# Perceiver layer: cross-attention, causal feature-map self-attention and gated feed-forward

A Trainium2 kernel in Tile, and a series of changes to it. Each change is traced through the code, then its result is given.

The kernel normalises 1024 tokens held in `xr`, runs cross-attention over 4096 context rows per batch, then causal self-attention on exponential features, then a gated feed-forward block with integer weights scaled by 1/127. Cross-attention walks 16 units, each one batch and one group of four heads. While `scores` and `product` of a unit run, `fill_in` emits pieces that finish the unit before and prepare the keys, values and maxima of the unit after. TensorE forms the products in PSUM, VectorE and ScalarE evacuate them, GpSimd does some elementwise work, and Tile derives the semaphores and the release of each slot from the tile accesses. All SBUF pools open at one time must share a partition, of which the Trainium skill's SBUF page gives about 208 KiB as usable.

## The inputs

The reference program's inputs, by name, type and shape:

~~~text
x: float32 [4, 256, 256]
ctx_1024: float32 [4, 4096, 256]
L0_xattn_Wq: float32 [256, 256]
L0_xattn_bq: float32 [256]
L0_xattn_Wk: float32 [256, 256]
L0_xattn_bk: float32 [256]
L0_xattn_Wv: float32 [256, 256]
L0_xattn_bv: float32 [256]
L0_xattn_Wh: float32 [256, 256]
L0_xattn_bh: float32 [256]
L0_attn_Wqkv: float32 [256, 768]
L0_attn_bqkv: float32 [768]
L0_attn_Wout: float32 [256, 256]
L0_attn_bout: float32 [256]
L0_attn_omega: float32 [2, 16, 16, 32]
L0_attn_quad_nodes: float32 [2]
L0_attn_quad_weights: float32 [2]
L0_ffn_w_gate: int32 [768, 256]
L0_ffn_w_up: int32 [768, 256]
L0_ffn_w_down: int32 [256, 768]
~~~

## The kernel

This version passes the check below.

~~~python
from contextlib import ExitStack
import numpy as np
import concourse.bass as bass
import concourse.tile as tile
from concourse import mybir
from concourse._compat import with_exitstack
from concourse.masks import make_identity
F32 = mybir.dt.float32
AF = mybir.ActivationFunctionType
ALU = mybir.AluOpType
AX = mybir.AxisListType
PSUM = bass.MemoryType.PSUM
P = 128
B, T, D = 4, 256, 256
S = 4096
H, HD = 16, 16
KC = D // P
NT = B * T // P
NQ = H // 4
CH = 512
NCH = S // CH
KT = CH // P
VW = H * (HD + 1) + 16
R, M = 2, 32
F = R * M
HID = 768
NH = HID // P
LN_EPS = 1e-5
@with_exitstack
def perceiver_layer(
    ctx: ExitStack, tc: tile.TileContext,
    x, ctxT, wqP, bqP, wkP, bkP, wvP, bvP, whT, bh,
    wqkv, bqkv, wout, bout, omega, nodes, weights, w_gate, w_up, w_down,
    out,
):
    nc = tc.nc
    const = ctx.enter_context(tc.tile_pool(name="const", bufs=1))
    def load(src, shape, name, dtype=F32, queue=None, pool=const):
        t = pool.tile(shape, dtype, tag=name, name=name)
        (queue or nc.scalar).dma_start(out=t, in_=src)
        return t
    xr = const.tile([P, NT, D], F32, tag="xr", name="xr")
    for t in range(NT):
        nc.scalar.dma_start(out=xr[:, t, :], in_=x[t * P : (t + 1) * P, :])
    wq_sb = load(wqP, [P, KC, NQ * P], "wq_sb")
    bq_sb = load(bqP, [P, NQ], "bq_sb")
    wk_sb = load(wkP, [P, KC, NQ * P], "wk_sb")
    bk_sb = load(bkP, [P, NQ], "bk_sb")
    wv_sb = load(wvP, [P, KC, VW], "wv_sb")
    bv_sb = load(bvP.partition_broadcast(P), [P, VW], "bv_sb")
    wh_sb = load(whT, [P, KC, D], "wh_sb")
    bh_sb = load(bh.partition_broadcast(P), [P, D], "bh_sb")
    wqkv_sb = load(wqkv, [P, KC, 3 * D], "wqkv_sb")
    bqkv_sb = load(bqkv.partition_broadcast(P), [P, 3 * D], "bqkv_sb")
    om_sb = load(omega, [P, 2, P], "om_sb")
    nod = load(nodes, [P, 1], "nod")
    wei = load(weights, [P, 1], "wei")
    wout_sb = load(wout, [P, KC, D], "wout_sb")
    bout_sb = load(bout.partition_broadcast(P), [P, D], "bout_sb")
    ident = const.tile([P, P], F32, tag="ident", name="ident")
    make_identity(nc, ident)
    eps = const.tile([P, 1], F32, tag="eps", name="eps")
    nc.gpsimd.memset(eps, LN_EPS)
    def layernorm(z, tiles, pool):
        n = len(tiles)
        mv = pool.tile([P, n, 2], F32, tag="ln_mv", name="ln_mv")
        for i, t in enumerate(tiles):
            st = pool.tile([P, 6], F32, tag="ln_st", name="ln_st")
            nc.vector.bn_stats(st, xr[:, t, :])
            nc.vector.bn_aggr(mv[:, i, :], st)
        rs = pool.tile([P, n], F32, tag="ln_rs", name="ln_rs")
        nc.scalar.activation(rs, mv[:, :, 1], AF.Sqrt, bias=eps)
        nc.vector.reciprocal(rs, rs)
        for i, t in enumerate(tiles):
            nc.vector.tensor_scalar(
                z[:, t, :], xr[:, t, :], mv[:, i, 0:1], rs[:, i : i + 1], ALU.subtract, ALU.mult
            )
    def transposed(dst, src, psum, tag):
        n = src.shape[1] // P
        ps = psum.tile([P, n, P], F32, tag=tag, name="tr")
        for k in range(n):
            nc.tensor.transpose(ps[:, k, :], src[:, k * P : (k + 1) * P], ident)
        nc.scalar.copy(dst, ps)
    cross_attention(tc, xr, ctxT, wq_sb, bq_sb, wk_sb, bk_sb, wv_sb, bv_sb, wh_sb, bh_sb,
                    ident, layernorm, transposed)
    late = ctx.enter_context(tc.tile_pool(name="late", bufs=1))
    ints = [
        load(src, shape, name, mybir.dt.int32, nc.sync, late)
        for src, shape, name in (
            (w_gate, [P, KC, HID], "wg_i"), (w_up, [P, KC, HID], "wu_i"), (w_down, [P, NH, D], "wd_i"))
    ]
    work = ctx.enter_context(tc.tile_pool(name="work", bufs=2))
    sq2s = late.tile([P, 1], F32, tag="sq2s", name="sq2s")
    nc.vector.tensor_scalar(sq2s, nod, 0.0, 2.0, ALU.max, ALU.mult)
    nc.scalar.activation(sq2s, sq2s, AF.Sqrt)
    fac = late.tile([P, 1], F32, tag="fac", name="fac")
    nc.vector.tensor_scalar(fac, wei, 0.0, 1.0 / M, ALU.max, ALU.mult)
    mask = late.tile([P, 3, P], F32, tag="mask", name="mask")
    nc.gpsimd.memset(mask, 1.0)
    for i in (0, 2):
        nc.gpsimd.affine_select(
            out=mask[:, i, :], in_=mask[:, i, :], compare_op=ALU.is_ge, fill=0.0, base=0,
            pattern=[[1, P]], channel_multiplier=-1,
        )
    z = late.tile([P, NT, D], F32, tag="z", name="z")
    zT = late.tile([P, KC, B * T], F32, tag="zT", name="zT")
    qkT = late.tile([P, 4, B * T], F32, tag="qkT", name="qkT")
    va = late.tile([P, NT, H, HD + 1], F32, tag="va", name="va")
    nc.gpsimd.memset(va[:, :, :, HD : HD + 1], 1.0)
    qk = late.tile([P, NT, 2 * D], F32, tag="qk", name="qk")
    nrm = late.tile([P, NT, 2 * H], F32, tag="nrm", name="nrm")
    att = late.tile([P, NT, D], F32, tag="att", name="att")
    with tc.tile_pool(name="ps_q", bufs=2, space=PSUM) as ps_q:
        layernorm(z, range(NT), work)
        for t in range(NT):
            ts = slice(t * P, (t + 1) * P)
            transposed(zT[:, :, ts], z[:, t, :], ps_q, "tr")
            pqk = ps_q.tile([P, 2 * D], F32, tag="pqk", name="pqk")
            pv = ps_q.tile([P, D], F32, tag="pv", name="pv")
            for ps, cols in ((pqk, slice(0, 2 * D)), (pv, slice(2 * D, 3 * D))):
                for k in range(KC):
                    nc.tensor.matmul(
                        ps, lhsT=zT[:, k, ts], rhs=wqkv_sb[:, k, cols], start=k == 0, stop=k == KC - 1
                    )
            nc.vector.tensor_tensor(qk[:, t, :], pqk, bqkv_sb[:, : 2 * D], ALU.add)
            nc.vector.tensor_tensor(
                va[:, t, :, :HD], pv.rearrange("p (h d) -> p h d", d=HD),
                bqkv_sb[:, 2 * D :].rearrange("p (h d) -> p h d", d=HD), ALU.add,
            )
            sq = work.tile([P, 2 * D], F32, tag="sq", name="sq")
            nc.gpsimd.tensor_tensor(sq, qk[:, t, :], qk[:, t, :], ALU.mult)
            nc.vector.tensor_reduce(nrm[:, t, :], sq.rearrange("p (h d) -> p h d", d=HD), AX.X, ALU.add)
        nc.scalar.activation(nrm, nrm, AF.Sqrt)
        nc.vector.tensor_scalar(nrm, nrm, 1e-12, None, ALU.max)
        nc.vector.reciprocal(nrm, nrm)
        for t in range(NT):
            qkn = work.tile([P, 2 * D], F32, tag="qkn", name="qkn")
            nc.vector.tensor_tensor(
                qkn.rearrange("p (h d) -> p h d", d=HD),
                qk[:, t, :].rearrange("p (h d) -> p h d", d=HD),
                nrm[:, t, :].unsqueeze(2).to_broadcast([P, 2 * H, HD]), ALU.mult,
            )
            transposed(qkT[:, :, t * P : (t + 1) * P], qkn, ps_q, "tr")
    with tc.tile_pool(name="ps_f", bufs=4, space=PSUM) as ps_f, \
            tc.tile_pool(name="ps_a", bufs=2, space=PSUM) as ps_a, \
            tc.tile_pool(name="ps_o", bufs=2, space=PSUM) as ps_o:
        def features(pair):
            rows = slice(32 * (pair % 4), 32 * (pair % 4) + 32)
            got = []
            for s in range(2):
                f = work.tile([P, B * T], F32, tag=f"f{s}", name=f"f{s}")
                for c in range(B * T // 512):
                    cs = slice(c * 512, (c + 1) * 512)
                    ps = ps_f.tile([P, 512], F32, tag="pf", name="pf")
                    nc.tensor.matmul(
                        ps, lhsT=om_sb[rows, pair // 4, :], rhs=qkT[rows, 2 * s + pair // 4, cs],
                        start=True, stop=True,
                    )
                    nc.vector.tensor_scalar(f[:, cs], ps, sq2s, nod, ALU.mult, ALU.subtract)
                nc.gpsimd.tensor_scalar(f, f, 20.0, -20.0, ALU.min, ALU.max)
                nc.scalar.activation(f, f, AF.Exp)
                if s == 1:
                    nc.vector.tensor_scalar(f, f, fac, None, ALU.mult)
                got.append(f)
            return got
        def attend(pair, qf, kf):
            po = ps_o.tile([P, NT, 2, HD + 1], F32, tag="po", name="po")
            for b in range(B):
                ats = []
                for j in range(2):
                    rows = slice(64 * j, 64 * j + 64)
                    t0 = b * T
                    pa = ps_a.tile([P, 3, P], F32, tag="pa", name="pa")
                    nc.tensor.matmul(
                        pa[:, 0:2, :], lhsT=kf[rows, t0 : t0 + P], rhs=qf[rows, t0 : t0 + T],
                        start=True, stop=True,
                    )
                    nc.tensor.matmul(
                        pa[:, 2, :], lhsT=kf[rows, t0 + P : t0 + T], rhs=qf[rows, t0 + P : t0 + T],
                        start=True, stop=True,
                    )
                    at = work.tile([P, 3, P], F32, tag="at", name="at", bufs=4)
                    nc.vector.tensor_tensor(at, pa, mask, ALU.mult)
                    ats.append(at)
                for j, at in enumerate(ats):
                    h = 2 * pair + j
                    nc.tensor.matmul(
                        po[:, 2 * b, j, :], lhsT=at[:, 0, :], rhs=va[:, 2 * b, h, :], start=True, stop=True
                    )
                    for i in range(2):
                        nc.tensor.matmul(
                            po[:, 2 * b + 1, j, :], lhsT=at[:, 1 + i, :], rhs=va[:, 2 * b + i, h, :],
                            start=i == 0, stop=i == 1,
                        )
            den = work.tile([P, NT, 2], F32, tag="den", name="den")
            nc.vector.tensor_scalar(den, po[:, :, :, HD], 1e-6, None, ALU.max)
            nc.vector.reciprocal(den, den)
            nc.vector.tensor_tensor(
                att[:, :, 2 * pair * HD : 2 * (pair + 1) * HD].rearrange("p t (j d) -> p t j d", d=HD),
                po[:, :, :, :HD], den.unsqueeze(3).to_broadcast([P, NT, 2, HD]), ALU.mult,
            )
        ready = features(0)
        for pair in range(H // 2):
            following = features(pair + 1) if pair + 1 < H // 2 else None
            attend(pair, *ready)
            ready = following
    wg, wu, wd = (
        late.tile(list(w.shape), F32, tag=f"w{i}", name=f"w{i}") for i, w in enumerate(ints)
    )
    for w, w_i in zip((wg, wu, wd), ints):
        nc.vector.tensor_scalar(w, w_i, 1.0 / 127.0, None, ALU.mult)
    with tc.tile_pool(name="ps_t", bufs=1, space=PSUM) as ps_t, \
            tc.tile_pool(name="ps_y", bufs=2, space=PSUM) as ps_y, \
            tc.tile_pool(name="ps_g", bufs=2, space=PSUM) as ps_g:
        for t in range(NT):
            oT = work.tile([P, KC, P], F32, tag="oT", name="oT")
            transposed(oT, att[:, t, :], ps_t, "tr")
            py = ps_y.tile([P, D], F32, tag="py", name="py")
            for k in range(KC):
                nc.tensor.matmul(py, lhsT=oT[:, k, :], rhs=wout_sb[:, k, :], start=k == 0, stop=k == KC - 1)
            y = work.tile([P, D], F32, tag="y", name="y")
            nc.vector.tensor_tensor(y, py, bout_sb, ALU.add)
            nc.gpsimd.tensor_tensor(xr[:, t, :], xr[:, t, :], y, ALU.add)
        for half in range(2):
            tiles = range(half * NT // 2, (half + 1) * NT // 2)
            layernorm(z, tiles, work)
            for t in tiles:
                transposed(zT[:, :, t * P : (t + 1) * P], z[:, t, :], ps_t, "tr")
        for half in range(2):
            tok = slice(half * 512, (half + 1) * 512)
            hT = work.tile([P, NH, 512], F32, tag="hT", name="hT")
            for n in range(NH):
                ns = slice(n * P, (n + 1) * P)
                pg = ps_g.tile([P, 512], F32, tag="pg", name="pg")
                pu = ps_g.tile([P, 512], F32, tag="pu", name="pu")
                for ps, w in ((pg, wg), (pu, wu)):
                    for k in range(KC):
                        nc.tensor.matmul(ps, lhsT=w[:, k, ns], rhs=zT[:, k, tok], start=k == 0, stop=k == KC - 1)
                sg = work.tile([P, 512], F32, tag="sg", name="sg")
                nc.scalar.activation(sg, pg, AF.Silu)
                nc.vector.tensor_tensor(hT[:, n, :], sg, pu, ALU.mult)
            for i in range(4):
                t = half * 4 + i
                pd = ps_y.tile([P, D], F32, tag="py", name="pd")
                for n in range(NH):
                    nc.tensor.matmul(
                        pd, lhsT=hT[:, n, i * P : (i + 1) * P], rhs=wd[:, n, :], start=n == 0, stop=n == NH - 1
                    )
                o = work.tile([P, D], F32, tag="o", name="o")
                nc.vector.tensor_tensor(o, pd, xr[:, t, :], ALU.add)
                nc.sync.dma_start(out=out[t * P : (t + 1) * P, :], in_=o)
def cross_attention(tc, xr, ctxT, wq_sb, bq_sb, wk_sb, bk_sb, wv_sb, bv_sb, wh_sb, bh_sb,
                    ident, layernorm, transposed):
    nc = tc.nc
    with ExitStack() as st:
        big = st.enter_context(tc.tile_pool(name="big", bufs=1))
        cpool = st.enter_context(tc.tile_pool(name="cpool", bufs=10))
        chunks = {}
        def load_ctx(b, which):
            for c in which:
                t = cpool.tile([P, KC, CH], F32, tag="ctx", name="ctx")
                nc.sync.dma_start(out=t, in_=ctxT[b, c])
                chunks[b, c] = t
        load_ctx(0, range(NCH))
        qT = big.tile([P, NQ, B * T], F32, tag="qT", name="qT")
        with tc.tile_pool(name="ln1", bufs=2) as ln1, tc.tile_pool(name="ps_i", bufs=2, space=PSUM) as ps_i:
            z = ln1.tile([P, NT, D], F32, tag="z1", name="z1", bufs=1)
            zT = ln1.tile([P, KC, B * T], F32, tag="zT1", name="zT1", bufs=1)
            layernorm(z, range(NT), ln1)
            for t in range(NT):
                transposed(zT[:, :, t * P : (t + 1) * P], z[:, t, :], ps_i, "tr")
            for c in range(B * T // 512):
                cs = slice(c * 512, (c + 1) * 512)
                for q in range(NQ):
                    ps = ps_i.tile([P, 512], F32, tag="pq", name="pq")
                    for k in range(KC):
                        nc.tensor.matmul(
                            ps, lhsT=wq_sb[:, k, q * P : (q + 1) * P], rhs=zT[:, k, cs],
                            start=k == 0, stop=k == KC - 1,
                        )
                    nc.vector.tensor_scalar(qT[:, q, cs], ps, bq_sb[:, q : q + 1], None, ALU.add)
        kpool = st.enter_context(tc.tile_pool(name="kpool", bufs=2))
        vpool = st.enter_context(tc.tile_pool(name="vpool", bufs=9))
        epool = st.enter_context(tc.tile_pool(name="epool", bufs=2))
        small = st.enter_context(tc.tile_pool(name="small", bufs=2))
        ps_s = st.enter_context(tc.tile_pool(name="ps_s", bufs=2, space=PSUM))
        ps_m = st.enter_context(tc.tile_pool(name="ps_m", bufs=2, space=PSUM))
        ps_v = st.enter_context(tc.tile_pool(name="ps_v", bufs=1, space=PSUM))
        ps_x = st.enter_context(tc.tile_pool(name="ps_x", bufs=1, space=PSUM))
        values = {}
        units = {}
        def prepare(u):
            b, q = divmod(u, NQ)
            kt = kpool.tile([P, S], F32, tag="kt", name="kt")
            mx = small.tile([P, 2, 4, NCH], F32, tag="mx", name="mx")
            neg = small.tile([P, 2, 4, 32], F32, tag="neg", name="neg")
            qa = small.tile([P, T], F32, tag="qa", name="qa")
            units[u] = kt, qa
            nc.gpsimd.memset(neg, 0.0)
            def value(c, i):
                if i == 0:
                    values[b, c] = vpool.tile([P, KT, VW], F32, tag="v", name="v")
                pv = ps_x.tile([P, VW], F32, tag="x", name="pv")
                for k in range(KC):
                    nc.tensor.matmul(
                        pv, lhsT=chunks[b, c][:, k, i * P : (i + 1) * P], rhs=wv_sb[:, k, :],
                        start=k == 0, stop=k == KC - 1,
                    )
                nc.vector.tensor_tensor(values[b, c][:, i, :], pv, bv_sb, ALU.add)
            def key(c):
                pk = ps_x.tile([P, CH], F32, tag="x", name="pk")
                for k in range(KC):
                    nc.tensor.matmul(
                        pk, lhsT=wk_sb[:, k, q * P : (q + 1) * P], rhs=chunks[b, c][:, k, :],
                        start=k == 0, stop=k == KC - 1,
                    )
                nc.scalar.activation(
                    kt[:, c * CH : (c + 1) * CH], pk, AF.Identity, bias=bk_sb[:, q : q + 1]
                )
            def maxima(c, i, j):
                rows = slice(32 * j, 32 * j + 32)
                pm = ps_m.tile([P, CH], F32, tag="pm", name="pm")
                t0 = b * T + i * P
                nc.tensor.matmul(
                    pm, lhsT=qT[rows, q, t0 : t0 + P], rhs=kt[rows, c * CH : (c + 1) * CH],
                    start=True, stop=True,
                )
                nc.vector.tensor_reduce(mx[:, i, j, c : c + 1], pm, AX.X, ALU.max)
            def shift():
                nc.vector.tensor_reduce(neg[:, :, :, 0], mx, AX.X, ALU.max, negate=True)
                pn = ps_x.tile([P, T], F32, tag="x", name="pn")
                for i in range(2):
                    nc.tensor.transpose(
                        pn[:, i * P : (i + 1) * P], neg[:, i].rearrange("p j r -> p (j r)"), ident
                    )
                nc.vector.tensor_tensor(qa, pn, qT[:, q, b * T : (b + 1) * T], ALU.add)
            work = []
            for c in range(NCH):
                work.append(lambda c=c: key(c))
                if q == 0:
                    work += [lambda c=c, i=i: value(c, i) for i in range(KT)]
                if c > 0:
                    work += [lambda c=c, i=i, j=j: maxima(c - 1, i, j) for i in range(2) for j in range(4)]
            work += [lambda i=i, j=j: maxima(NCH - 1, i, j) for i in range(2) for j in range(4)]
            return work + [shift]
        at_rest = big.tile([P, 16], F32, tag="at_rest", name="at_rest")
        nc.vector.tensor_reduce(at_rest, ident.rearrange("p (a r) -> p r a", r=16), AX.X, ALU.add)
        at_row = big.tile([P, 8], F32, tag="at_row", name="at_row")
        nc.vector.tensor_reduce(at_row, ident.rearrange("p (a r) -> p a r", r=16), AX.X, ALU.add)
        rows_of = {}
        def finish(u, av):
            b, q = divmod(u, NQ)
            if q % 2 == 0:
                rows_of[b] = small.tile([P, KC, 2, 4, 2, 8], F32, tag="oT1", name="oT1")
            oT = rows_of[b]
            on = small.tile([P, 2, 4, HD], F32, tag="on", name="on")
            apart = [small.tile([P, 4, 16, HD], F32, tag="apart", name="apart") for _ in range(2)]
            def normalise():
                pt = ps_x.tile([P, 2, 4, 32], F32, tag="x", name="pt")
                for i in range(2):
                    nc.tensor.transpose(
                        pt[:, i].rearrange("p j r -> p (j r)"), av[:, i * P : (i + 1) * P], ident
                    )
                rd = small.tile([P, 2, 4], F32, tag="rd", name="rd")
                nc.vector.reciprocal(rd, pt[:, :, :, HD])
                nc.vector.tensor_tensor(
                    on, pt[:, :, :, :HD], rd.unsqueeze(3).to_broadcast([P, 2, 4, HD]), ALU.mult
                )
                for i in range(2):
                    for j in range(4):
                        nc.gpsimd.tensor_tensor(
                            apart[i][:, j], on[:, i, j, :].unsqueeze(1).to_broadcast([P, 16, HD]),
                            at_rest.unsqueeze(2).to_broadcast([P, 16, HD]), ALU.mult,
                        )
            def regroup():
                pr = ps_x.tile([P, KC, 4, 2, 8], F32, tag="x", name="pr")
                for i in range(2):
                    for j in range(4):
                        for k in range(KC):
                            nc.tensor.matmul(
                                pr[:, k, j, i, :],
                                lhsT=apart[i][:, j, 8 * k : 8 * k + 8, :].rearrange("p r d -> p (r d)"),
                                rhs=at_row, start=True, stop=True,
                            )
                nc.vector.tensor_copy(oT[:, :, q % 2], pr)
            def project():
                t = 2 * b + q // 2
                py = ps_x.tile([P, D], F32, tag="x", name="py1")
                for k in range(KC):
                    nc.tensor.matmul(
                        py, lhsT=oT[:, k].rearrange("p g j i a -> p (g j i a)"), rhs=wh_sb[:, k, :],
                        start=k == 0, stop=k == KC - 1,
                    )
                y = small.tile([P, D], F32, tag="y1", name="y1")
                nc.vector.tensor_tensor(y, py, bh_sb, ALU.add)
                nc.gpsimd.tensor_tensor(xr[:, t, :], xr[:, t, :], y, ALU.add)
            return [normalise, regroup] + ([project] if q % 2 == 1 else [])
        for piece in prepare(0):
            piece()
        after = []
        for u in range(B * NQ):
            b, q = divmod(u, NQ)
            if b + 1 < B and q >= 2:
                load_ctx(b + 1, range(0, 2) if q == 2 else range(2, NCH))
            kt, qa = units.pop(u)
            fill = after + (prepare(u + 1) if u + 1 < B * NQ else [])
            n_steps = S // (2 * P)
            slots, done, step = 2 * (n_steps - 2), 0, 0
            def fill_in():
                nonlocal done, step
                step += 1
                while done < len(fill) and done * slots < step * len(fill):
                    fill[done]()
                    done += 1
            pav = ps_v.tile([P, T], F32, tag="pav", name="pav")
            def scores(n):
                es = []
                for g in range(2):
                    ps = ps_s.tile([P, 2, 2, T], F32, tag="ps", name="ps")
                    for i in range(2):
                        for j in range(2):
                            rows = slice(32 * (2 * g + j), 32 * (2 * g + j) + 32)
                            ks = slice((2 * n + i) * P, (2 * n + i + 1) * P)
                            nc.tensor.matmul(
                                ps[:, j, i, :], lhsT=kt[rows, ks], rhs=qa[rows, :], start=True, stop=True
                            )
                    e = epool.tile([P, 2, 2, T], F32, tag=f"e{g}", name=f"e{g}")
                    nc.scalar.activation(e, ps, AF.Exp, scale=0.25)
                    es.append(e)
                    fill_in()
                return es
            def product(n, es):
                for i in range(2):
                    t = 2 * n + i
                    v = values[b, t // KT]
                    for h in range(4):
                        c0 = (4 * q + h) * (HD + 1)
                        nc.tensor.matmul(
                            pav[32 * h : 32 * h + 32, :], lhsT=v[:, t % KT, c0 : c0 + 32],
                            rhs=es[h // 2][:, h % 2, i, :], start=t == 0, stop=t == S // P - 1,
                        )
            es = scores(0)
            for n in range(n_steps):
                following = scores(n + 1) if n + 1 < n_steps else None
                product(n, es)
                es = following
            av = small.tile([P, T], F32, tag="av", name="av")
            nc.vector.tensor_copy(av, pav)
            after = finish(u, av)
        for piece in after:
            piece()
def _heads_apart(w, ones):
    out = np.zeros((H, 32) + w.shape[1:], w.dtype)
    out[:, 1 : 1 + HD] = w.reshape((H, HD) + w.shape[1:])
    if ones:
        out[:, 0] = 1
    return out.reshape((H * 32,) + w.shape[1:])
def _rows(w):
    return w.reshape(-1, P, w.shape[-1]).transpose(1, 0, 2)
def _laid_out(x, ctx_1024, p):
    f32 = np.float32
    wv = np.zeros((VW, D), f32)
    bv = np.zeros((VW,), f32)
    wv[: H * (HD + 1)].reshape(H, HD + 1, D)[:, :HD] = p["xattn_Wv"].reshape(H, HD, D)
    bv[: H * (HD + 1)].reshape(H, HD + 1)[:, :HD] = p["xattn_bv"].reshape(H, HD)
    bv[: H * (HD + 1)].reshape(H, HD + 1)[:, HD] = 1
    om = np.zeros((2, 4, 2, HD, 2, R, M), f32)
    by_head = p["attn_omega"].transpose(1, 2, 0, 3).reshape(2, 4, 2, HD, R, M)
    for j in range(2):
        om[:, :, j, :, j] = by_head[:, :, j]
    per_feature = lambda v: np.tile(np.repeat(v, M), 2).reshape(P, 1)
    return {
        "x": x.reshape(B * T, D),
        "ctxT": ctx_1024.reshape(B, NCH, CH, KC, P).transpose(0, 1, 4, 3, 2),
        "wqP": _rows(_heads_apart(p["xattn_Wq"], False).T),
        "bqP": _heads_apart(p["xattn_bq"], False).reshape(NQ, P).T,
        "wkP": _rows(_heads_apart(p["xattn_Wk"], False).T),
        "bkP": _heads_apart(p["xattn_bk"], True).reshape(NQ, P).T,
        "wvP": _rows(wv.T),
        "bvP": bv,
        "whT": _rows(p["xattn_Wh"].T),
        "bh": p["xattn_bh"],
        "wqkv": _rows(p["attn_Wqkv"]),
        "bqkv": p["attn_bqkv"],
        "wout": _rows(p["attn_Wout"]),
        "bout": p["attn_bout"],
        "omega": om.reshape(2, P, P).transpose(1, 0, 2),
        "nodes": per_feature(p["attn_quad_nodes"]),
        "weights": per_feature(p["attn_quad_weights"]),
        "w_gate": _rows(p["ffn_w_gate"].T),
        "w_up": _rows(p["ffn_w_up"].T),
        "w_down": _rows(p["ffn_w_down"].T),
    }
def kernel(**inputs):
    import concourse.bacc as _bacc
    from concourse.bass_utils import run_bass_kernel_spmd as _run
    params = {k[3:]: np.asarray(v) for k, v in inputs.items() if k.startswith("L0_")}
    laid_out = _laid_out(np.asarray(inputs["x"]), np.asarray(inputs["ctx_1024"]), params)
    nc = _bacc.Bacc("TRN2", target_bir_lowering=False, num_devices=1)
    arrays, args = {}, []
    for name, a in laid_out.items():
        a = np.ascontiguousarray(a)
        arrays[f"in_{name}_dram"] = a
        args.append(
            nc.dram_tensor(f"in_{name}_dram", a.shape, mybir.dt.from_np(a.dtype), kind="ExternalInput").ap()
        )
    out = nc.dram_tensor("out_0_dram", (B * T, D), F32, kind="ExternalOutput").ap()
    with tile.TileContext(nc) as tc:
        perceiver_layer(tc, *args, out)
    r = _run(nc, [arrays], core_ids=[0])
    return r.results[0]["out_0_dram"].reshape(B, T, D)
~~~

## The check

Each version is built for the chip and then run in the instruction-level simulator with its race detector on. The run must end, and the outputs must be finite and agree with the reference within bounds. A version can fail by a data race (a PSUM bank conflict among them), a semaphore race, a deadlock, NaN or inf, wrong values, a read of memory that it has not written, or a refusal by the build. The simulator fills memory that was never written with NaN and refuses most reads of bytes that still belong to an earlier tile. Tile gives a tile its slot at its first write; tiles of one tag take their slots in the order in which the code first writes them, while other ready work may be reordered; a deadlock over slots is found when the kernel is built.

## Change 1, to the kernel above

~~~diff
--- before.py
+++ after.py
@@ -50,13 +50,6 @@
     bv_sb = load(bvP.partition_broadcast(P), [P, VW], "bv_sb")
     wh_sb = load(whT, [P, KC, D], "wh_sb")
     bh_sb = load(bh.partition_broadcast(P), [P, D], "bh_sb")
-    wqkv_sb = load(wqkv, [P, KC, 3 * D], "wqkv_sb")
-    bqkv_sb = load(bqkv.partition_broadcast(P), [P, 3 * D], "bqkv_sb")
-    om_sb = load(omega, [P, 2, P], "om_sb")
-    nod = load(nodes, [P, 1], "nod")
-    wei = load(weights, [P, 1], "wei")
-    wout_sb = load(wout, [P, KC, D], "wout_sb")
-    bout_sb = load(bout.partition_broadcast(P), [P, D], "bout_sb")
     ident = const.tile([P, P], F32, tag="ident", name="ident")
     make_identity(nc, ident)
     eps = const.tile([P, 1], F32, tag="eps", name="eps")
@@ -84,6 +77,13 @@
     cross_attention(tc, xr, ctxT, wq_sb, bq_sb, wk_sb, bk_sb, wv_sb, bv_sb, wh_sb, bh_sb,
                     ident, layernorm, transposed)
     late = ctx.enter_context(tc.tile_pool(name="late", bufs=1))
+    wqkv_sb = load(wqkv, [P, KC, 3 * D], "wqkv_sb", queue=nc.sync, pool=late)
+    bqkv_sb = load(bqkv.partition_broadcast(P), [P, 3 * D], "bqkv_sb", queue=nc.sync, pool=late)
+    om_sb = load(omega, [P, 2, P], "om_sb", queue=nc.sync, pool=late)
+    nod = load(nodes, [P, 1], "nod", queue=nc.sync, pool=late)
+    wei = load(weights, [P, 1], "wei", queue=nc.sync, pool=late)
+    wout_sb = load(wout, [P, KC, D], "wout_sb", queue=nc.sync, pool=late)
+    bout_sb = load(bout.partition_broadcast(P), [P, D], "bout_sb", queue=nc.sync, pool=late)
     ints = [
         load(src, shape, name, mybir.dt.int32, nc.sync, late)
         for src, shape, name in (
@@ -255,6 +255,10 @@
     with ExitStack() as st:
         big = st.enter_context(tc.tile_pool(name="big", bufs=1))
         cpool = st.enter_context(tc.tile_pool(name="cpool", bufs=10))
+        kpool = st.enter_context(tc.tile_pool(name="kpool", bufs=2))
+        vpool = st.enter_context(tc.tile_pool(name="vpool", bufs=9))
+        epool = st.enter_context(tc.tile_pool(name="epool", bufs=2))
+        small = st.enter_context(tc.tile_pool(name="small", bufs=2))
         chunks = {}
         def load_ctx(b, which):
             for c in which:
@@ -263,10 +267,10 @@
                 chunks[b, c] = t
         load_ctx(0, range(NCH))
         qT = big.tile([P, NQ, B * T], F32, tag="qT", name="qT")
-        with tc.tile_pool(name="ln1", bufs=2) as ln1, tc.tile_pool(name="ps_i", bufs=2, space=PSUM) as ps_i:
-            z = ln1.tile([P, NT, D], F32, tag="z1", name="z1", bufs=1)
-            zT = ln1.tile([P, KC, B * T], F32, tag="zT1", name="zT1", bufs=1)
-            layernorm(z, range(NT), ln1)
+        with tc.tile_pool(name="ln1", bufs=1) as ln1, tc.tile_pool(name="ps_i", bufs=2, space=PSUM) as ps_i:
+            z = ln1.tile([P, NT, D], F32, tag="z1", name="z1")
+            zT = ln1.tile([P, KC, B * T], F32, tag="zT1", name="zT1")
+            layernorm(z, range(NT), small)
             for t in range(NT):
                 transposed(zT[:, :, t * P : (t + 1) * P], z[:, t, :], ps_i, "tr")
             for c in range(B * T // 512):
@@ -279,10 +283,6 @@
                             start=k == 0, stop=k == KC - 1,
                         )
                     nc.vector.tensor_scalar(qT[:, q, cs], ps, bq_sb[:, q : q + 1], None, ALU.add)
-        kpool = st.enter_context(tc.tile_pool(name="kpool", bufs=2))
-        vpool = st.enter_context(tc.tile_pool(name="vpool", bufs=9))
-        epool = st.enter_context(tc.tile_pool(name="epool", bufs=2))
-        small = st.enter_context(tc.tile_pool(name="small", bufs=2))
         ps_s = st.enter_context(tc.tile_pool(name="ps_s", bufs=2, space=PSUM))
         ps_m = st.enter_context(tc.tile_pool(name="ps_m", bufs=2, space=PSUM))
         ps_v = st.enter_context(tc.tile_pool(name="ps_v", bufs=1, space=PSUM))
~~~

The change moves seven self-attention loads from const to late on the sync queue, opens kpool, vpool, epool and small before ln1, and draws the first layernorm's tiles from small. Two things are to be checked: whether const, big, cpool, kpool, vpool, epool, small and ln1 fit in a partition together, and whether the late loads land only after earlier tiles' bytes are released and before their readers.

With seven loads moved out, `const` holds `xr` at 8 KiB, `wq_sb` and `wk_sb` at 4 each and smaller tiles, 23.0 KiB in all. `big` takes 16.1, `cpool` 10 × 4 = 40, `kpool` 2 × 16 = 32, `vpool` 9 × 4.5 = 40.5 and `epool` 16. `small` takes 19.8, which includes two slots each of `ln_mv`, `ln_st` and `ln_rs`. `z1` and `zT1` add 8 each in `ln1`. The sum is 203.4 KiB, inside the usable 208.

`late` opens after `cross_attention` returns, when its `ExitStack` has closed its own pools; `const` stays open. A DMA into a `late` tile waits for the release of earlier tiles in its bytes, and a release depends on every accessor of its tile. The readers, from `wqkv_sb[:, k, cols]` to `bout_sb`, access the loaded tiles themselves, so each waits for the full completion of its DMA.

In that phase `late` holds 116.1 KiB, `work` 64.4 and `const` 23.0. They total 203.5 KiB, so both phases have room.

Verdict: it passes the check.

Result: the version passed the check.

## Change 2, on top of change 1

~~~diff
--- before.py
+++ after.py
@@ -50,6 +50,13 @@
     bv_sb = load(bvP.partition_broadcast(P), [P, VW], "bv_sb")
     wh_sb = load(whT, [P, KC, D], "wh_sb")
     bh_sb = load(bh.partition_broadcast(P), [P, D], "bh_sb")
+    wqkv_sb = load(wqkv, [P, KC, 3 * D], "wqkv_sb")
+    bqkv_sb = load(bqkv.partition_broadcast(P), [P, 3 * D], "bqkv_sb")
+    om_sb = load(omega, [P, 2, P], "om_sb")
+    nod = load(nodes, [P, 1], "nod")
+    wei = load(weights, [P, 1], "wei")
+    wout_sb = load(wout, [P, KC, D], "wout_sb")
+    bout_sb = load(bout.partition_broadcast(P), [P, D], "bout_sb")
     ident = const.tile([P, P], F32, tag="ident", name="ident")
     make_identity(nc, ident)
     eps = const.tile([P, 1], F32, tag="eps", name="eps")
~~~

The change restores the seven self-attention loads into const on the scalar queue, while the later loads of the same names into late stay. Two things are to be checked: whether every self-attention read uses a fully loaded copy of its weights, and whether const with both copies' space fits a partition beside the cross-attention pools and ln1, and later beside late and work.

After `cross_attention` returns, `wqkv_sb = load(wqkv, [P, KC, 3 * D], "wqkv_sb", queue=nc.sync, pool=late)` and the six lines below it rebind all seven names. The self-attention readers stand below these lines, so each accesses the `late` tile and waits for that tile's DMA. Every read therefore uses loaded data, and the first place holds.

The copies in `const` still own bytes: `wqkv_sb` 6 KiB, `bqkv_sb` 3, `wout_sb` 2, `om_sb` and `bout_sb` 1 each, plus two 32-byte columns. They bring `const` to 36.0 KiB. When `ln1` opens, `big` at 16.1, `cpool` 40, `kpool` 32, `vpool` 40.5, `epool` 16 and `small` 19.8 are open as well, 200.4 KiB in all. `z1` and `zT1` need 8 each, which makes 216.4 against about 208 usable.

A second fault follows: `const` 36.0, `late` 116.1 and `work` 64.4 make 216.5 KiB. Both later pools open only after `cross_attention`, so `ln1` is the pool that first finds no room.

Verdict: the build refuses it.

Result: the version was refused by the build.

~~~text
ValueError: Not enough space for pool "ln1" with 16 kb per partition, max_allocated=0 in MemoryType.SB. There was 7.40625 kb per partition left
  Pool allocated at kernel.py:277
  line 516, in kernel: perceiver_layer(tc, *args, out)
~~~

## Change 3, on top of change 1

~~~diff
--- before.py
+++ after.py
@@ -267,10 +267,10 @@
                 chunks[b, c] = t
         load_ctx(0, range(NCH))
         qT = big.tile([P, NQ, B * T], F32, tag="qT", name="qT")
-        with tc.tile_pool(name="ln1", bufs=1) as ln1, tc.tile_pool(name="ps_i", bufs=2, space=PSUM) as ps_i:
-            z = ln1.tile([P, NT, D], F32, tag="z1", name="z1")
-            zT = ln1.tile([P, KC, B * T], F32, tag="zT1", name="zT1")
-            layernorm(z, range(NT), small)
+        with tc.tile_pool(name="ln1", bufs=2) as ln1, tc.tile_pool(name="ps_i", bufs=2, space=PSUM) as ps_i:
+            z = ln1.tile([P, NT, D], F32, tag="z1", name="z1", bufs=1)
+            zT = ln1.tile([P, KC, B * T], F32, tag="zT1", name="zT1", bufs=1)
+            layernorm(z, range(NT), ln1)
             for t in range(NT):
                 transposed(zT[:, :, t * P : (t + 1) * P], z[:, t, :], ps_i, "tr")
             for c in range(B * T // 512):
~~~

The change takes the first layernorm's ln_mv, ln_st and ln_rs from ln1 instead of small, with ln1 at two buffers and z1 and zT1 held at one. Two things are to be checked: whether ln1 with these tiles fits a partition beside const and the already open cross-attention pools, and whether every tile of ln1 has its last reader before its bytes are reused.

`ln1` holds `z1` and `zT1` at one slot of 8 KiB each. `ln_mv`, `ln_st` and `ln_rs` have two slots each at 64, 32 and 32 bytes, 256 bytes together. `const` is 23.0 KiB, `big` 16.1, `cpool` 40, `kpool` 32, `vpool` 40.5, `epool` 16, and `small` without these tiles 19.6. With `ln1` the sum is 203.4 KiB, inside the usable 208.

The eight `ln_st` tiles share two slots, and each is read by `nc.vector.bn_aggr(mv[:, i, :], st)` before its slot goes to the `bn_stats` two iterations on. `ln_mv` and `ln_rs` are one tile each, last read by the `tensor_scalar` that writes `z[:, t, :]`. The transposes read `z1`, and the `wq_sb` matmuls read `zT1` up to `c` = 1, `q` = 3.

`ln1` then closes. The SBUF pools opened next are `late` and `work`, after `cross_attention`. A first write into them waits for the releases of earlier tiles in those bytes, and each release depends on all of its tile's accessors, so every reader of `ln1` precedes the reuse.

Verdict: it passes the check.

Result: the version passed the check.

## Change 4, to the kernel above

~~~diff
--- before.py
+++ after.py
@@ -255,6 +255,10 @@
     with ExitStack() as st:
         big = st.enter_context(tc.tile_pool(name="big", bufs=1))
         cpool = st.enter_context(tc.tile_pool(name="cpool", bufs=10))
+        kpool = st.enter_context(tc.tile_pool(name="kpool", bufs=2))
+        vpool = st.enter_context(tc.tile_pool(name="vpool", bufs=9))
+        epool = st.enter_context(tc.tile_pool(name="epool", bufs=2))
+        small = st.enter_context(tc.tile_pool(name="small", bufs=2))
         chunks = {}
         def load_ctx(b, which):
             for c in which:
@@ -405,7 +409,7 @@
             kt, qa = units.pop(u)
             fill = after + (prepare(u + 1) if u + 1 < B * NQ else [])
             n_steps = S // (2 * P)
-            slots, done, step = 2 * (n_steps - 2), 0, 0
+            slots, done, step = 4 * (n_steps - 2), 0, 0
             def fill_in():
                 nonlocal done, step
                 step += 1
@@ -439,6 +443,7 @@
                             pav[32 * h : 32 * h + 32, :], lhsT=v[:, t % KT, c0 : c0 + 32],
                             rhs=es[h // 2][:, h % 2, i, :], start=t == 0, stop=t == S // P - 1,
                         )
+                    fill_in()
             es = scores(0)
             for n in range(n_steps):
                 following = scores(n + 1) if n + 1 < n_steps else None
~~~

The change opens kpool, vpool, epool and small a second time, ahead of ln1, and spreads the fill pieces over added fill_in calls in product with slots doubled. Two things are to be checked: whether all pools open at once, both sets included, fit a partition beside const, and whether every piece of fill is emitted before the next unit reads kt, qa and values.

Between the two openings of the four pools, tiles come from `cpool`, `big`, `ln1` and `ps_i`. `prepare`, `scores` and `finish` run below the second openings, which rebind the names. A pool's bytes are its tags' slots, so the first set takes none. With `ln1` open, `const` 36.0, `big` 16.1, `cpool` 40 and `ln1` 16.3 make 108.4 KiB. After `ln1` closes, the second set adds 32 + 40.5 + 16 + 19.6 to the remaining 92.1, giving 200.2 of 208.

`n_steps` is 16 and `slots` 56. `scores` and `product` each call `fill_in` twice and each run 16 times: 64 calls. At `step` 56, `done * slots < step * len(fill)` reduces to `done < len(fill)`, so the loop empties the list. That is the second call in `scores(14)`, before the next unit's `units.pop(u)`.

The added pieces fall between matmuls that accumulate in `pav`. The Trainium skill's PSUM page confines a first matmul's clearing to its own 2 KiB bank. The pieces write `ps_x` and `ps_m`, in other banks, so the sums in `pav` stand.

Verdict: it passes the check.

Result: the version passed the check.

## Change 5, to the kernel above

~~~diff
--- before.py
+++ after.py
@@ -84,6 +84,13 @@
     cross_attention(tc, xr, ctxT, wq_sb, bq_sb, wk_sb, bk_sb, wv_sb, bv_sb, wh_sb, bh_sb,
                     ident, layernorm, transposed)
     late = ctx.enter_context(tc.tile_pool(name="late", bufs=1))
+    wqkv_sb = load(wqkv, [P, KC, 3 * D], "wqkv_sb", queue=nc.sync, pool=late)
+    bqkv_sb = load(bqkv.partition_broadcast(P), [P, 3 * D], "bqkv_sb", queue=nc.sync, pool=late)
+    om_sb = load(omega, [P, 2, P], "om_sb", queue=nc.sync, pool=late)
+    nod = load(nodes, [P, 1], "nod", queue=nc.sync, pool=late)
+    wei = load(weights, [P, 1], "wei", queue=nc.sync, pool=late)
+    wout_sb = load(wout, [P, KC, D], "wout_sb", queue=nc.sync, pool=late)
+    bout_sb = load(bout.partition_broadcast(P), [P, D], "bout_sb", queue=nc.sync, pool=late)
     ints = [
         load(src, shape, name, mybir.dt.int32, nc.sync, late)
         for src, shape, name in (
@@ -255,6 +262,10 @@
     with ExitStack() as st:
         big = st.enter_context(tc.tile_pool(name="big", bufs=1))
         cpool = st.enter_context(tc.tile_pool(name="cpool", bufs=10))
+        kpool = st.enter_context(tc.tile_pool(name="kpool", bufs=2))
+        vpool = st.enter_context(tc.tile_pool(name="vpool", bufs=9))
+        epool = st.enter_context(tc.tile_pool(name="epool", bufs=2))
+        small = st.enter_context(tc.tile_pool(name="small", bufs=2))
         chunks = {}
         def load_ctx(b, which):
             for c in which:
@@ -279,10 +290,6 @@
                             start=k == 0, stop=k == KC - 1,
                         )
                     nc.vector.tensor_scalar(qT[:, q, cs], ps, bq_sb[:, q : q + 1], None, ALU.add)
-        kpool = st.enter_context(tc.tile_pool(name="kpool", bufs=2))
-        vpool = st.enter_context(tc.tile_pool(name="vpool", bufs=9))
-        epool = st.enter_context(tc.tile_pool(name="epool", bufs=2))
-        small = st.enter_context(tc.tile_pool(name="small", bufs=2))
         ps_s = st.enter_context(tc.tile_pool(name="ps_s", bufs=2, space=PSUM))
         ps_m = st.enter_context(tc.tile_pool(name="ps_m", bufs=2, space=PSUM))
         ps_v = st.enter_context(tc.tile_pool(name="ps_v", bufs=1, space=PSUM))
~~~

The change adds second loads of seven self-attention weights into late on the sync queue, keeping those in const, and opens kpool, vpool, epool and small before ln1. Two things are to be checked: whether const with its seven weights fits a partition beside ln1 and all cross-attention SBUF pools, and whether const, late and work together fit with both copies present.

The lines that open `kpool`, `vpool`, `epool` and `small` now stand just after `cpool`, on the stack `st`, so they are open when `with tc.tile_pool(name="ln1", bufs=2)` is reached. `const` keeps its seven self-attention tiles, 13.1 KiB of its 36.0. `big` adds 16.1, `cpool` 40, `kpool` 2 × 16 = 32, `vpool` 9 × 4.5 = 40.5, `epool` 16 and `small` 19.6, which makes 200.2 KiB.

`ln1` needs 8 KiB for `z1`, 8 for `zT1` and 256 bytes for two slots each of `ln_mv`, `ln_st` and `ln_rs`. The total is 216.4 KiB against about 208 usable, so `ln1` cannot be placed.

The second place breaks too. `late` grows from 103.1 to 116.1 KiB with its own copies, and `work` takes 64.4, of which the two `hT` slots are 24. With `const` at 36.0 they make 216.5. `late` and `work` open only after `cross_attention` returns, so the build meets the shortage at `ln1` first.

Verdict: the build refuses it.

Result: the version was refused by the build.

~~~text
ValueError: Not enough space for pool "ln1" with 16.25 kb per partition, max_allocated=0 in MemoryType.SB. There was 7.65625 kb per partition left
  Pool allocated at kernel.py:277
  line 516, in kernel: perceiver_layer(tc, *args, out)
~~~

## Change 6, on top of change 4

~~~diff
--- before.py
+++ after.py
@@ -267,10 +267,10 @@
                 chunks[b, c] = t
         load_ctx(0, range(NCH))
         qT = big.tile([P, NQ, B * T], F32, tag="qT", name="qT")
-        with tc.tile_pool(name="ln1", bufs=2) as ln1, tc.tile_pool(name="ps_i", bufs=2, space=PSUM) as ps_i:
-            z = ln1.tile([P, NT, D], F32, tag="z1", name="z1", bufs=1)
-            zT = ln1.tile([P, KC, B * T], F32, tag="zT1", name="zT1", bufs=1)
-            layernorm(z, range(NT), ln1)
+        with tc.tile_pool(name="ln1", bufs=1) as ln1, tc.tile_pool(name="ps_i", bufs=2, space=PSUM) as ps_i:
+            z = ln1.tile([P, NT, D], F32, tag="z1", name="z1")
+            zT = ln1.tile([P, KC, B * T], F32, tag="zT1", name="zT1")
+            layernorm(z, range(NT), small)
             for t in range(NT):
                 transposed(zT[:, :, t * P : (t + 1) * P], z[:, t, :], ps_i, "tr")
             for c in range(B * T // 512):
@@ -409,7 +409,7 @@
             kt, qa = units.pop(u)
             fill = after + (prepare(u + 1) if u + 1 < B * NQ else [])
             n_steps = S // (2 * P)
-            slots, done, step = 4 * (n_steps - 2), 0, 0
+            slots, done, step = 2 * (n_steps - 2), 0, 0
             def fill_in():
                 nonlocal done, step
                 step += 1
@@ -443,7 +443,6 @@
                             pav[32 * h : 32 * h + 32, :], lhsT=v[:, t % KT, c0 : c0 + 32],
                             rhs=es[h // 2][:, h % 2, i, :], start=t == 0, stop=t == S // P - 1,
                         )
-                    fill_in()
             es = scores(0)
             for n in range(n_steps):
                 following = scores(n + 1) if n + 1 < n_steps else None
~~~

The change draws the first layernorm's tiles from small, sets ln1 to one buffer, removes fill_in from product and halves slots. Two things are to be checked: whether the fill_in calls left in scores emit every piece of fill before the next unit needs its results, and whether const, ln1 and all cross-attention pools open with them fit a partition.

`n_steps` is 4096 // 256 = 16 and `slots` is 28. `scores` calls `fill_in` once per `g` and runs 16 times in a unit, 32 calls. At call 28 the test `done * slots < step * len(fill)` reduces to `done < len(fill)`, so the `while` empties the list, 107 pieces at the longest. Call 28 is the second in `scores(13)`, before `product(12)`, and the next unit's `units.pop(u)` comes later.

A piece that writes `values[b + 1, 1]` needs the slot of `values[b, 0]`, since `vpool` has nine. `product(1)` of the running unit releases it, reading only `es` and values prepared before this unit, so no circle closes.

At the `layernorm` call `small` is the pool opened first under that name, and it holds 256 bytes. With `const` 36.0, `big` 16.1, `cpool` 40 and `ln1` 16, the sum is 108.4 KiB. After `ln1` closes, the second openings add 32 + 40.5 + 16 + 19.6 to 92.4, giving about 200.4 of the usable 208.

Verdict: it passes the check.

Result: the version passed the check.
